# A change to a kernel

A Trainium2 kernel in raw Bass. Each change is traced through the code before it is run; then its result is given, and at the end why.

## The inputs

The reference program's inputs, by name, type and shape:

~~~text
x: float32 [50000, 160]
src: int32 [50000]
dst: int32 [50000]
edge_attr_32: float32 [50000, 32]
node_vec1: float32 [50000, 1]
L0_gnn_W1: float32 [64, 8, 64]
L0_gnn_W2: float32 [32, 8, 64]
L0_gnn_W3: float32 [64, 8, 32]
L0_gnn_W4: float32 [32, 8, 32]
L0_gnn_Wm: float32 [160, 160]
L0_gnn_bm: float32 [160]
L0_gnn_Wu: float32 [320, 160]
L0_gnn_bu: float32 [160]
~~~

## The kernel

This version passes the check below.

~~~python
from contextlib import ExitStack
import concourse.bass as bass
from concourse import mybir
F32 = mybir.dt.float32
BF16 = mybir.dt.bfloat16
I32 = mybir.dt.int32
U32 = mybir.dt.uint32
ALU = mybir.AluOpType
ACT = mybir.ActivationFunctionType
P = 128
TILES = 4
M1 = 4
M2 = 8
GE = P * TILES
D = 160
NS, NV, DE = 64, 32, 32
NQ = 12
NPROD = 22
USES = 7
EPS = 1e-5
def shift(group, by, m=M1):
    j, u = group
    return j + (u + by) // m, (u + by) % m
def number(group, m=M1):
    return group[0] * m + group[1]
def at_least(group, least, m=M1):
    return not isinstance(group[0], int) or number(group, m) >= least
def run_slots(engine, slot, first, last, loop_from, loop_to, m=M1):
    assert loop_from % m == 0 and loop_to % m == 0
    for s in range(first, loop_from):
        slot((s // m, s % m))
    with engine.Fori(loop_from // m, loop_to // m) as j:
        for u in range(m):
            slot((j, u))
    for s in range(loop_to, last):
        slot((s // m, s % m))
def build(nc, x, x_t, dst_idx, src_idx, src_row, edge_attr, w1, w2, w3, w4, wm_t, wu, bu, ident, select,
          sum_select, lower, trash, out):
    n_nodes = x.shape[0]
    n_groups = dst_idx.shape[0]
    n_rows = (n_nodes + 2 * P - 1) // P * P
    full = n_nodes // GE
    rest = (n_nodes - full * GE) // TILES
    n_out = full + (rest > 0)
    assert rest * TILES + full * GE == n_nodes
    agg = nc.dram_tensor("agg", [n_rows, D], F32, kind="Internal").ap()
    with ExitStack() as ctx:
        def sb(name, shape, dt=F32):
            return ctx.enter_context(nc.sbuf_tensor(name, shape, dt))
        def two(name, shape, dt=F32):
            return [sb(f"{name}{u}", shape, dt) for u in range(2)]
        def sem(name):
            return ctx.enter_context(nc.semaphore(name))
        ident_sb = sb("ident_sb", [P, P])
        ident_bf = sb("ident_bf", [P, P], BF16)
        select_sb = sb("select_sb", [3 * DE, NQ * P], BF16)
        sum_sb = sb("sum_sb", [P, NV])
        lower_sb = sb("lower_sb", [P, P])
        trash_sb = sb("trash_sb", [P, TILES])
        ones_bf = sb("ones_bf", [P, 1], BF16)
        w1_sb = sb("w1_sb", [P, 4, NS])
        w2_sb = sb("w2_sb", [P, 2, NS])
        w3_sb = sb("w3_sb", [P, P])
        w4_sb = sb("w4_sb", [P, 2, NV])
        wc_s = sb("wc_s", [P, D])
        wc_v = sb("wc_v", [97, D])
        wux_a = sb("wux_a", [P, D])
        wux_b = sb("wux_b", [P, TILES, D])
        SET_ROWS = 7
        start_rows = sb("start_rows", [P, SET_ROWS * D])
        dst_sb = [sb(f"dst_sb{u}", [P, TILES], I32) for u in range(M1)]
        src_sb = [sb(f"src_sb{u}", [P, TILES], I32) for u in range(M1)]
        row_sb = [sb(f"row_sb{u}", [P, TILES, P], I32) for u in range(M1)]
        e_sb = [sb(f"e_sb{u}", [P, TILES, DE]) for u in range(M1)]
        e_low = sb("e_low", [P, TILES, DE])
        e3 = two("e3", [P, TILES, 3, DE], BF16)
        xg = two("xg", [P, TILES, D])
        spread = sb("spread", [P, TILES, 4, P])
        eT = two("eT", [3 * DE, GE], BF16)
        XY = two("XY", [P, 6, GE])
        prod = two("prod", [P, NPROD, GE])
        S_sb = two("S_sb", [P, GE])
        V_sb = two("V_sb", [97, GE])
        same = two("same", [P, TILES, P])
        same_low = two("same_low", [P, TILES, P], BF16)
        msg = two("msg", [P, TILES, D])
        summed = [sb(f"summed{u}", [P, 2, 2 * D + 2]) for u in range(M1)]
        to_trash = sb("to_trash", [P, TILES])
        moved = sb("moved", [P, TILES])
        row_idx = [sb(f"row_idx{u}", [P, TILES], I32) for u in range(M1)]
        stage = prod[0][:, :, :].rearrange("p n e -> p (n e)")
        wm_a, wm_b = stage[:, 0:225], stage[0:32, 225:450]
        wu2_a, wu2_b = stage[:, 450:610], stage[0:32, 610:770]
        wux_st = stage[:, 770:930]
        select_st = stage[0:3 * DE, 1024:1024 + NQ * P]
        nodes = prod[0][:, :, :].rearrange("p n e -> p (n e)")
        nodes2 = prod[1][:, :, :].rearrange("p n e -> p (n e)")
        an = [nodes[:, b * 640:(b + 1) * 640] for b in range(4)]
        yn = [nodes[:, (4 + b) * 640:(5 + b) * 640] for b in range(4)]
        on = [nodes[:, (8 + b) * 640:(9 + b) * 640] for b in range(4)]
        xT = [nodes2[:, b * 640:(b + 1) * 640] for b in range(M2)]
        stats = two("stats", [P, TILES, 6])
        mv = two("mv", [P, TILES, 2])
        eps_sb = sb("eps_sb", [P, 1])
        std = two("std", [P, TILES])
        rstd = two("rstd", [P, TILES])
        shift_n = two("shift_n", [P, TILES])
        ps = ctx.enter_context(nc.psum_tensor("ps", [P, 8, 512], F32))
        M_BANK, S_BANK, V_BANK, T_BANK, E_BANK = 0, 2, 3, 4, 6
        msg_ps = ps[:, M_BANK:M_BANK + 2, 0:2 * D]
        sum_ps = ps[:, M_BANK:M_BANK + 2, 0:2 * D + 2]
        consts_in = sem("consts_in")
        start_rows_in = sem("start_rows_in")
        table_set = [sem(f"table_set{u}") for u in range(3)]
        dst_e_in = [sem(f"dst_e_in{u}") for u in range(M1)]
        src_in = [sem(f"src_in{u}") for u in range(M1)]
        x_gathered = [sem(f"x_gathered{u}") for u in range(M1)]
        scattered = sem("scattered")
        xT_in = [sem(f"xT_in{b}") for b in range(M2)]
        agg_in = [sem(f"agg_in{b}") for b in range(M2)]
        nodes_out = [sem(f"nodes_out{b}") for b in range(M2)]
        e_rests = sem("e_rests")
        parts_added_pool = sem("parts_added_pool")
        same_low_done = sem("same_low_done")
        pool_passed = sem("pool_passed")
        wc_ready = sem("wc_ready")
        t_ready = sem("t_ready")
        e_ready = sem("e_ready")
        S_ready = sem("S_ready")
        V_ready = sem("V_ready")
        msg_ready = sem("msg_ready")
        summed_ready = sem("summed_ready")
        upd_ready = sem("upd_ready")
        x_spread = sem("x_spread")
        e_rounded = sem("e_rounded")
        scaled = sem("scaled")
        t_free = sem("t_free")
        S_copied = sem("S_copied")
        V_copied = sem("V_copied")
        msg_copied = sem("msg_copied")
        summed_copied = sem("summed_copied")
        std_done = sem("std_done")
        normed = sem("normed")
        setup_done = sem("setup_done")
        wc_copied = sem("wc_copied")
        multiplied = sem("multiplied")
        parts_added_dve = sem("parts_added_dve")
        same_done = sem("same_done")
        idx_step = sem("idx_step")
        ln_step = sem("ln_step")
        dve_passed = sem("dve_passed")
        rstd_step = sem("rstd_step")
        LN = 9
        CONSTS = 18
        STEADY = 20
        AHEAD = M2 - 1
        PIECES = n_rows // P // SET_ROWS
        DVE_SETUP = 14
        def hold(engine, passed):
            engine.sem_inc(passed, 1)
        block = ctx.enter_context(nc.Block())
        @block.sync
        def _(sp):
            def load_dst_e(g):
                if at_least(g, 4):
                    sp.wait_ge(x_gathered[g[1]], g[0] * 64)
                    sp.wait_ge(e_rests, number(g) * 2 - 6)
                sp.dma_start(dst_sb[g[1]][:, :], dst_idx[number(g), :, :]).then_inc(dst_e_in[g[1]], 16)
                sp.dma_start(e_sb[g[1]][:, :, :], edge_attr[number(g), :, :, :]).then_inc(dst_e_in[g[1]], 16)
            def start_table(k):
                if k >= 3:
                    sp.wait_ge(table_set[k % 3], 16 * (k // 3))
                sp.dma_start(agg.rearrange("(p k r) d -> p k (r d)", p=P, r=SET_ROWS)[:, k, :],
                             start_rows[:, :]).then_inc(table_set[k % 3], 16)
            def load_src(g):
                if at_least(g, 4):
                    sp.wait_ge(idx_step, number(g) * 3 - 9)
                sp.dma_start(src_sb[g[1]][:, :], src_idx[number(g), :, :]).then_inc(src_in[g[1]], 16)
                sp.dma_start(row_sb[g[1]][:, :, :],
                             src_row[number(g), :, :].to_broadcast([P, GE])
                             .rearrange("p (s e) -> p s e", s=TILES)).then_inc(src_in[g[1]], 16)
            def slot(s):
                if not isinstance(s[0], int) or 0 <= number(s) + 5 < n_groups:
                    load_dst_e(shift(s, 5))
                if not isinstance(s[0], int) or 0 <= number(s) < n_groups:
                    load_src(s)
                if isinstance(s[0], int) and number(s) < 5:
                    for k in range(PIECES * (number(s) + 1) // 6, PIECES * (number(s) + 2) // 6):
                        start_table(k)
            load_dst_e((0, 0))
            load_dst_e((0, 1))
            sp.dma_start(start_rows[:, :].rearrange("p (r d) -> p r d", r=SET_ROWS),
                         bu.unsqueeze(0).to_broadcast([P, SET_ROWS, D])).then_inc(start_rows_in, 16)
            for to, frm in (
                (select_st, select), (wm_a, wm_t[0:P, :]), (wm_b, wm_t[P:D, :]),
                (wu2_a, wu[D:D + P, :]), (wu2_b, wu[D + P:2 * D, :]),
                (ident_sb[:, :], ident), (sum_sb[:, :], sum_select), (lower_sb[:, :], lower),
                (trash_sb[:, :], trash), (wux_a[:, :], wu[0:P, :]),
                *((wux_st[32 * q:32 * q + 32, :], wu[P:D, :]) for q in range(TILES)), (w3_sb[:, :], w3), (w4_sb[:, :, :], w4),
            ):
                sp.dma_start(to, frm).then_inc(consts_in, 16)
            sp.dma_start(w1_sb[:, :, :], w1).then_inc(consts_in, 16)
            sp.dma_start(w2_sb[:, :, :], w2).then_inc(consts_in, 16)
            load_dst_e((0, 2))
            load_dst_e((0, 3))
            sp.wait_ge(start_rows_in, 16)
            run_slots(sp, slot, -1, n_groups, 8, (n_groups - 5) // M1 * M1)
            def load_xT(c):
                if at_least(c, M2, M2):
                    sp.wait_ge(upd_ready, number(c, M2) - M2 + 1)
                sp.dma_start(xT[c[1]], x_t[number(c, M2), :, :]).then_inc(xT_in[c[1]], 16)
            def load_agg(c):
                if at_least(c, 4, M2):
                    sp.wait_ge(ln_step, number(c, M2) * LN - 4 * LN + 1)
                parts = rest if isinstance(c[0], int) and number(c, M2) == full else P
                sp.dma_start(an[c[1] % 4][0:parts, :],
                             agg[bass.ds(number(c, M2) * GE, parts * TILES), :].rearrange("(p s) d -> p (s d)", s=TILES)
                             ).then_inc(agg_in[c[1]], 16)
            sp.wait_ge(S_ready, n_groups)
            sp.wait_ge(V_ready, n_groups)
            for b in range(AHEAD):
                load_xT((0, b))
            sp.wait_ge(scattered, 16 * TILES * n_groups)
            def node_slot(c):
                load_agg(c)
                if not isinstance(c[0], int) or number(c, M2) + AHEAD < n_out:
                    load_xT(shift(c, AHEAD, M2))
            run_slots(sp, node_slot, 0, n_out, M2, (full - AHEAD) // M2 * M2, M2)
        @block.gpsimd
        def _(pool):
            def gather(g, q):
                if q == 0:
                    pool.wait_ge(dst_e_in[g[1]], g[0] * 32 + 32)
                    if at_least(g, 2):
                        pool.wait_ge(x_spread, number(g) * 4 - 4)
                hold(pool, pool_passed)
                nc.gpsimd.indirect_dma_start(
                    xg[g[1] % 2][:, q, :], None, x,
                    bass.IndirectOffsetOnAxis(dst_sb[g[1]][:, q:q + 1].bitcast(U32), 0)
                ).then_inc(x_gathered[g[1]], 16)
            def e_rest(g, step):
                pool.wait_ge(e_rounded, number(g) * 2 + step + 1)
                high, mid, low = (e3[g[1] % 2][:, :, k, :] for k in range(3))
                if step == 0:
                    if at_least(g, 1):
                        pool.wait_ge(e_rests, number(g) * 2)
                    nc.gpsimd.tensor_tensor(e_low[:, :, :], e_sb[g[1]][:, :, :], high, ALU.subtract).then_inc(e_rests, 1)
                else:
                    pool.wait_ge(e_rests, number(g) * 2 + 1)
                    nc.gpsimd.tensor_tensor(low, e_low[:, :, :], mid, ALU.subtract).then_inc(e_rests, 1)
            def add_parts(g, step):
                if step == 0:
                    pool.wait_ge(multiplied, number(g) * NQ + NQ + 2)
                else:
                    pool.wait_ge(parts_added_pool, number(g) * 2 + 1)
                total = prod[g[1] % 2][:, 16, :]
                nc.gpsimd.tensor_tensor(total, total, prod[g[1] % 2][:, 18 + 2 * step, :],
                                        ALU.add).then_inc(parts_added_pool, 1)
            def mask_same(g):
                if not at_least(g, 1):
                    pool.wait_ge(consts_in, 16 * CONSTS)
                pool.wait_ge(same_done, number(g) + 1)
                if at_least(g, 2):
                    pool.wait_ge(summed_ready, number(g) - 1)
                nc.gpsimd.tensor_tensor(same_low[g[1] % 2][:, :, :], same[g[1] % 2][:, :, :],
                                        lower_sb[:, :].unsqueeze(1).to_broadcast([P, TILES, P]),
                                        ALU.mult).then_inc(same_low_done, 1)
            def scatter(g, q):
                if q == 0:
                    pool.wait_ge(summed_copied, number(g) + 1)
                    pool.wait_ge(idx_step, number(g) * 3 + 3)
                if at_least(g, 1) or q:
                    pool.wait_ge(scattered, number(g) * 64 + q * 16)
                else:
                    for u in range(3):
                        pool.wait_ge(table_set[u], 16 * ((PIECES - u + 2) // 3))
                hold(pool, pool_passed)
                nc.gpsimd.indirect_dma_start(
                    agg, bass.IndirectOffsetOnAxis(row_idx[g[1]][:, q:q + 1].bitcast(U32), 0),
                    summed[g[1]][:, q // 2, q % 2 * D:(q % 2 + 1) * D], None, compute_op=ALU.add).then_inc(scattered, 16)
            def first_tile(n):
                return max(0, min(TILES * (n - 3), 19 * (n - 5) // 4 - 2))
            assert first_tile(STEADY) == TILES * (STEADY - 3)
            def slot(s):
                live = lambda d: not isinstance(s[0], int) or 0 <= number(s) + d < n_groups
                if isinstance(s[0], int) and number(s) < STEADY:
                    tiles = [((t // TILES // M1, t // TILES % M1), t % TILES)
                             for t in range(first_tile(number(s)), first_tile(number(s) + 1))]
                    split = 0 if number(s) == 5 else TILES
                else:
                    split = TILES
                    tiles = [(shift(s, -3), q) for q in range(TILES)] if live(-3) else []
                for q in range(TILES):
                    for tile in tiles[:split][q:q + 1]:
                        scatter(*tile)
                    if live(2):
                        gather(shift(s, 2), q)
                    if q < 2 and live(-1):
                        add_parts(shift(s, -1), q)
                    if q == 2 and live(-1):
                        mask_same(shift(s, -1))
                    if q % 2 == 1 and live(2):
                        e_rest(shift(s, 2), q // 2)
                for tile in tiles[split:]:
                    scatter(*tile)
            run_slots(pool, slot, -2, n_groups + 3, STEADY, (n_groups - 2) // M1 * M1)
            def node_slot(c):
                n = number(c, M2)
                parts = rest if isinstance(n, int) and n == full else P
                pool.wait_ge(normed, n + 1)
                hold(pool, pool_passed)
                pool.dma_start(out[bass.ds(n * GE, parts * TILES), :].rearrange("(p s) d -> p (s d)", s=TILES),
                               on[c[1] % 4][0:parts, :]).then_inc(nodes_out[c[1]], 16)
            run_slots(pool, node_slot, 0, n_out, M2, full // M2 * M2, M2)
            for b in range(M2):
                pool.wait_ge(nodes_out[b], 16 * ((n_out - b + M2 - 1) // M2))
        @block.scalar
        def _(act):
            act.wait_ge(consts_in, 16 * CONSTS)
            half = 0.5 ** 0.5
            nc.scalar.mul(w1_sb[:, :, :], w1_sb[:, :, :], half / (64 * 8) ** 0.5).then_inc(scaled, 1)
            nc.scalar.mul(w2_sb[:, :, :], w2_sb[:, :, :], half / (3 * 32 * 8) ** 0.5).then_inc(scaled, 1)
            nc.scalar.mul(w3_sb[:, :], w3_sb[:, :], half / (64 * 8) ** 0.5).then_inc(scaled, 1)
            nc.scalar.mul(w4_sb[:, :, :], w4_sb[:, :, :], half / (32 * 8) ** 0.5).then_inc(scaled, 1)
            act.sem_inc(t_free, 2)
            def spread_x(g, k):
                if k == 0:
                    act.wait_ge(x_gathered[g[1]], g[0] * 64 + 64)
                    if at_least(g, 1):
                        act.wait_ge(t_ready, number(g) * USES - USES + 5)
                    frm = xg[g[1] % 2][:, :, 0:NS].unsqueeze(2).to_broadcast([P, TILES, 2, NS])
                    to = spread[:, :, 0, :].rearrange("p q (r a) -> p q r a", r=2)
                else:
                    frm = xg[g[1] % 2][:, :, NS + k - 1:D:3].unsqueeze(2).to_broadcast([P, TILES, 4, NV])
                    to = spread[:, :, k, :].rearrange("p q (r a) -> p q r a", r=4)
                nc.scalar.activation(to, frm, ACT.Copy).then_inc(x_spread, 1)
            def evacuate(g, k):
                if k == 0 and at_least(g, 2):
                    act.wait_ge(multiplied, number(g) * NQ - NQ + 2)
                act.wait_ge(t_ready, number(g) * USES + k + 1)
                bank = ps[:, T_BANK + (g[1] * USES + k) % 2, :]
                if k == 0:
                    to, frm = eT[g[1] % 2][:, :], bank.bitcast(BF16)[0:3 * DE, 0:GE]
                else:
                    to, frm = XY[g[1] % 2][:, k - 1, :], bank
                nc.scalar.activation(to, frm, ACT.Copy).then_inc(t_free, 1)
            def round_e(g, step):
                if step == 0:
                    act.wait_ge(dst_e_in[g[1]], g[0] * 32 + 32)
                    if at_least(g, 2):
                        act.wait_ge(t_ready, number(g) * USES - 2 * USES + 1)
                else:
                    act.wait_ge(e_rests, number(g) * 2 + 1)
                nc.scalar.activation(e3[g[1] % 2][:, :, step, :], (e_low if step else e_sb[g[1]])[:, :, :],
                                     ACT.Copy).then_inc(e_rounded, 1)
            def copy_S(g):
                act.wait_ge(S_ready, number(g) + 1)
                if at_least(g, 2):
                    act.wait_ge(msg_ready, number(g) - 1)
                nc.scalar.activation(S_sb[g[1] % 2][:, :], ps[:, S_BANK, :], ACT.Copy).then_inc(S_copied, 1)
            def copy_V(g):
                act.wait_ge(V_ready, number(g) + 1)
                if at_least(g, 2):
                    act.wait_ge(msg_ready, number(g) - 1)
                nc.scalar.activation(V_sb[g[1] % 2][0:96, :], ps[0:96, V_BANK, :], ACT.Copy).then_inc(V_copied, 1)
            def copy_msg(g):
                act.wait_ge(msg_ready, number(g) + 1)
                if at_least(g, 2):
                    act.wait_ge(summed_ready, number(g) - 1)
                nc.scalar.activation(msg[g[1] % 2][:, :, :].rearrange("p (a b) d -> p a (b d)", a=2), msg_ps,
                                     ACT.Copy).then_inc(msg_copied, 1)
            def copy_summed(g):
                act.wait_ge(summed_ready, number(g) + 1)
                if at_least(g, 4):
                    act.wait_ge(scattered, number(g) * 64 - 192)
                nc.scalar.activation(summed[g[1]][:, :, :], sum_ps, ACT.Copy).then_inc(summed_copied, 1)
            def slot(s):
                live = lambda d: not isinstance(s[0], int) or 0 <= number(s) + d < n_groups
                if live(0):
                    for k in range(4, 7):
                        evacuate(s, k)
                if live(2):
                    round_e(shift(s, 2), 0)
                if live(1):
                    evacuate(shift(s, 1), 0)
                    for k in range(2):
                        spread_x(shift(s, 1), k)
                if live(-2):
                    copy_msg(shift(s, -2))
                if live(1):
                    for k in range(2, 4):
                        spread_x(shift(s, 1), k)
                if live(-2):
                    copy_summed(shift(s, -2))
                if live(2):
                    round_e(shift(s, 2), 1)
                if live(1):
                    evacuate(shift(s, 1), 1)
                if live(-1):
                    copy_V(shift(s, -1))
                if live(1):
                    evacuate(shift(s, 1), 2)
                    evacuate(shift(s, 1), 3)
                if live(-1):
                    copy_S(shift(s, -1))
            run_slots(act, slot, -2, n_groups + 2, 8, (n_groups - 2) // M1 * M1)
            def node_slot(c):
                n, v = number(c, M2), c[1] % 2
                if at_least(c, 1, M2):
                    d = shift(c, -1, M2)
                    m, b = number(d, M2), d[1] % 4
                    parts = rest if isinstance(m, int) and m == full else P
                    act.wait_ge(rstd_step, m * 2 + 2)
                    if at_least(d, 4, M2):
                        stored = shift(d, -4, M2)
                        act.wait_ge(nodes_out[stored[1]], stored[0] * 16 + 16)
                    for q in range(TILES):
                        last = nc.scalar.activation(on[b][0:parts, q * D:(q + 1) * D], yn[b][0:parts, q * D:(q + 1) * D],
                                                    ACT.Identity, bias=shift_n[b % 2][0:parts, q:q + 1],
                                                    scale=rstd[b % 2][0:parts, q:q + 1])
                    last.then_inc(normed, 1)
                if not isinstance(n, int) or n < n_out:
                    parts = rest if isinstance(n, int) and n == full else P
                    act.wait_ge(ln_step, n * LN + LN)
                    if at_least(c, 2, M2):
                        act.wait_ge(rstd_step, n * 2 - 2)
                    nc.scalar.activation(std[v][0:parts], mv[v][0:parts, :, 1], ACT.Sqrt,
                                         bias=eps_sb[0:parts, :]).then_inc(std_done, 1)
            run_slots(act, node_slot, 0, n_out + 1, M2, full // M2 * M2, M2)
        @block.vector
        def _(dve):
            nc.vector.memset(ones_bf[:, :], 1.0).then_inc(setup_done, 1)
            nc.vector.memset(eps_sb[:, :], EPS).then_inc(setup_done, 1)
            for u in range(2):
                nc.vector.memset(V_sb[u][96:97, :], 1.0).then_inc(setup_done, 1)
            dve.wait_ge(consts_in, 16 * CONSTS)
            nc.vector.tensor_copy(ident_bf[:, :], ident_sb[:, :]).then_inc(setup_done, 1)
            nc.vector.tensor_copy(select_sb[:, :], select_st).then_inc(setup_done, 1)
            nc.vector.scalar_tensor_tensor(wux_a[:, 0:P], ident_sb[:, :], 2.0, wux_a[:, 0:P],
                                           ALU.mult, ALU.add).then_inc(setup_done, 1)
            nc.vector.memset(wux_b[:, :, :], 0.0).then_inc(setup_done, 1)
            nc.vector.scalar_tensor_tensor(wux_st[:, P:D], sum_sb[:, :], 2.0, wux_st[:, P:D],
                                           ALU.mult, ALU.add).then_inc(setup_done, 1)
            dve.wait_ge(setup_done, 9)
            for q in range(TILES):
                rows = slice(32 * q, 32 * q + 32)
                nc.vector.tensor_copy(wux_b[rows, q, :], wux_st[rows, :]).then_inc(setup_done, 1)
            dve.wait_ge(wc_ready, 1)
            nc.vector.tensor_copy(wc_s[:, :], ps[:, M_BANK, 0:D]).then_inc(wc_copied, 1)
            nc.vector.tensor_copy(wc_v[:, :], ps[0:97, M_BANK + 1, 0:D]).then_inc(wc_copied, 1)
            dve.wait_ge(setup_done, DVE_SETUP - 1)
            nc.vector.memset(to_trash[:, :], 0.0).then_inc(setup_done, 1)
            dve.sem_inc(multiplied, 2)
            def multiply(g, q):
                if q == 0:
                    if at_least(g, 2):
                        dve.wait_ge(S_ready, number(g) - 1)
                        dve.wait_ge(V_ready, number(g) - 1)
                    dve.wait_ge(t_free, number(g) * USES + 4)
                if q == 4:
                    dve.wait_ge(t_free, number(g) * USES + 7)
                if q == 6:
                    dve.wait_ge(t_free, number(g) * USES + 9)
                dve.wait_ge(e_ready, number(g) * NQ + q + 1)
                tiles = XY[g[1] % 2]
                if q < 4:
                    count, first, frm = 1, q, tiles[:, 0:1, :]
                elif q < 6:
                    count, first, frm = 3, 4 + 3 * (q - 4), tiles[:, 1:4, :]
                else:
                    fours, i = divmod(q - 6, 3)
                    step = 4 + fours - (1 + i)
                    count, first, frm = 2, 10 + 2 * (q - 6), tiles[:, 1 + i:4 + fours + 1:step, :]
                edge = ps[:, E_BANK + q % 2, :].unsqueeze(1).to_broadcast([P, count, GE])
                nc.vector.tensor_tensor(prod[g[1] % 2][:, first:first + count, :], frm, edge,
                                        ALU.mult).then_inc(multiplied, 1)
            def add_parts(g, step):
                if step == 0:
                    dve.wait_ge(multiplied, number(g) * NQ + 9 + 2)
                else:
                    dve.wait_ge(parts_added_dve, number(g) * 2 + 1)
                total = prod[g[1] % 2][:, 10, :]
                nc.vector.tensor_tensor(total, total, prod[g[1] % 2][:, 12 + 2 * step, :],
                                        ALU.add).then_inc(parts_added_dve, 1)
            def find_same(g):
                dve.wait_ge(src_in[g[1]], g[0] * 32 + 32)
                if at_least(g, 2):
                    dve.wait_ge(summed_ready, number(g) - 1)
                nc.vector.tensor_tensor(same[g[1] % 2][:, :, :], row_sb[g[1]][:, :, :],
                                        src_sb[g[1]][:, :].unsqueeze(2).to_broadcast([P, TILES, P]),
                                        ALU.is_equal).then_inc(same_done, 1)
            def rows(g, step):
                n = number(g)
                if step == 1:
                    dve.wait_ge(idx_step, n * 3 + 1)
                    dve.wait_ge(summed_copied, n + 1)
                    nc.vector.scalar_tensor_tensor(moved[:, :].rearrange("p (a b) -> p a b", a=2),
                                                   summed[g[1]][:, :, 2 * D:2 * D + 2], 1.0,
                                                   to_trash[:, :].rearrange("p (a b) -> p a b", a=2),
                                                   ALU.min, ALU.mult).then_inc(idx_step, 1)
                    return
                if step == 2:
                    dve.wait_ge(idx_step, n * 3 + 2)
                    if at_least(g, 4):
                        dve.wait_ge(scattered, n * 64 - 192)
                    nc.vector.tensor_tensor(row_idx[g[1]][:, :], moved[:, :], src_sb[g[1]][:, :],
                                            ALU.add).then_inc(idx_step, 1)
                    return
                if at_least(g, 1):
                    dve.wait_ge(idx_step, n * 3)
                dve.wait_ge(src_in[g[1]], g[0] * 32 + 32)
                nc.vector.tensor_tensor(to_trash[:, :], trash_sb[:, :], src_sb[g[1]][:, :],
                                        ALU.subtract).then_inc(idx_step, 1)
            dve.wait_ge(setup_done, DVE_SETUP)
            def slot(s):
                live = lambda d: not isinstance(s[0], int) or 0 <= number(s) + d < n_groups
                for q in range(NQ):
                    if q in (1, 6) and live(-1):
                        add_parts(shift(s, -1), q // 6)
                    if q == 3 and live(-1):
                        find_same(shift(s, -1))
                    if q in (3, 9, 11) and live(-2):
                        rows(shift(s, -2), (3, 9, 11).index(q))
                    if live(0):
                        multiply(s, q)
            run_slots(dve, slot, 0, n_groups + 2, 8, n_groups // M1 * M1)
            def node_slot(c):
                n, b, v = number(c, M2), c[1] % 4, c[1] % 2
                parts = rest if isinstance(n, int) and n == full else P
                y, st, m = yn[b][0:parts], stats[v][0:parts], mv[v][0:parts]
                if not isinstance(n, int) or n < n_out:
                    dve.wait_ge(upd_ready, n + 1)
                    dve.wait_ge(agg_in[c[1]], c[0] * 16 + 16)
                    if at_least(c, 4, M2):
                        dve.wait_ge(normed, n - 3)
                    nc.vector.tensor_tensor(y.rearrange("p (a e) -> p a e", a=2),
                                            ps[0:parts, 2 * b:2 * b + 2, 0:2 * D],
                                            an[b][0:parts].rearrange("p (a e) -> p a e", a=2),
                                            ALU.add).then_inc(ln_step, 1)
                if at_least(c, 1, M2):
                    d = shift(c, -1, M2)
                    k, w = number(d, M2), d[1] % 2
                    some = rest if isinstance(k, int) and k == full else P
                    dve.wait_ge(std_done, k + 1)
                    if at_least(d, 2, M2):
                        dve.wait_ge(normed, k - 1)
                    nc.vector.reciprocal(rstd[w][0:some], std[w][0:some]).then_inc(rstd_step, 1)
                    dve.wait_ge(rstd_step, k * 2 + 1)
                    nc.vector.scalar_tensor_tensor(shift_n[w][0:some], mv[w][0:some, :, 0], -1.0,
                                                   rstd[w][0:some], ALU.mult, ALU.mult).then_inc(rstd_step, 1)
                if not isinstance(n, int) or n < n_out:
                    dve.wait_ge(ln_step, n * LN + 1)
                    for q in range(TILES):
                        nc.vector.bn_stats(st[:, q, :], y[:, q * D:(q + 1) * D]).then_inc(ln_step, 1)
                    if at_least(c, 2, M2):
                        dve.wait_ge(rstd_step, n * 2 - 2)
                    for q in range(TILES):
                        dve.wait_ge(ln_step, n * LN + 2 + q)
                        hold(dve, dve_passed)
                        nc.vector.bn_aggr(m[:, q, :], st[:, q, :]).then_inc(ln_step, 1)
            run_slots(dve, node_slot, 0, n_out + 1, M2, full // M2 * M2, M2)
        @block.tensor
        def _(pe):
            pe.wait_ge(consts_in, 16 * CONSTS)
            nc.tensor.matmul(ps[:, M_BANK, 0:D], wm_a[:, 0:P], wu2_a, start=True, stop=False)
            nc.tensor.matmul(ps[:, M_BANK, 0:D], wm_b[:, 0:P], wu2_b, start=False, stop=True)
            nc.tensor.matmul(ps[0:97, M_BANK + 1, 0:D], wm_a[:, P:225], wu2_a, start=True, stop=False)
            nc.tensor.matmul(ps[0:97, M_BANK + 1, 0:D], wm_b[:, P:225], wu2_b, start=False,
                             stop=True).then_inc(wc_ready, 1)
            pe.wait_ge(wc_copied, 2)
            pe.wait_ge(setup_done, DVE_SETUP)
            pe.wait_ge(scaled, 4)
            def bank_free(g, k):
                pe.wait_ge(t_free, number(g) * USES + k + 1)
            def transpose_x(g, k):
                pe.wait_ge(x_spread, number(g) * 4 + k + 1)
                bank_free(g, k + 1)
                for q in range(TILES):
                    last = nc.tensor.transpose(ps[:, T_BANK + (g[1] * USES + k + 1) % 2, q * P:(q + 1) * P],
                                               spread[:, q, k, :], ident_sb[:, :])
                last.then_inc(t_ready, 1)
            def transpose_e(g):
                pe.wait_ge(e_rests, number(g) * 2 + 2)
                bank_free(g, 0)
                bank = ps[:, T_BANK + g[1] * USES % 2, :].bitcast(BF16)
                for q in range(TILES):
                    last = nc.tensor.transpose(bank[0:3 * DE, q * P:(q + 1) * P],
                                               e3[g[1] % 2][:, q, :, :].rearrange("p k c -> p (k c)"), ident_bf[:, :])
                last.then_inc(t_ready, 1)
            def times_w3(g, h):
                bank_free(g, 5 + h)
                nc.tensor.matmul(ps[:, T_BANK + (g[1] * USES + 5 + h) % 2, :], w3_sb[64 * h:64 * h + 64, :],
                                 XY[g[1] % 2][64 * h:64 * h + 64, 0, :], start=True, stop=True).then_inc(t_ready, 1)
            def replicate(g, q):
                if q == 0:
                    pe.wait_ge(t_free, number(g) * USES + 3)
                pe.wait_ge(multiplied, number(g) * NQ + q + 1)
                nc.tensor.matmul(ps[:, E_BANK + q % 2, :], select_sb[:, q * P:(q + 1) * P], eT[g[1] % 2][:, :],
                                 start=True, stop=True).then_inc(e_ready, 1)
            def contract(g, n):
                if n == 0:
                    pe.wait_ge(multiplied, number(g) * NQ + NQ + 2)
                    if at_least(g, 1):
                        pe.wait_ge(V_copied, number(g))
                        pe.wait_ge(S_copied, number(g))
                if n == 4:
                    pe.wait_ge(parts_added_dve, number(g) * 2 + 2)
                    pe.wait_ge(parts_added_pool, number(g) * 2 + 2)
                def scalars(quarter, k, half, start, stop):
                    tile, w = (k, w1_sb[:, k, :]) if k < 4 else (10 + 6 * (k - 4), w2_sb[:, k - 4, :])
                    return nc.tensor.matmul(ps[32 * quarter:32 * quarter + 32, S_BANK, :], w[:, 32 * half:32 * half + 32],
                                            prod[g[1] % 2][:, tile, :], start=start, stop=stop)
                for i in range(3):
                    if n >= 4:
                        scalars(i, 3 * (n - 4) + i, 1, n == 4, n == 5)
                        continue
                    tile, w = (4 + 3 * n + i, w4_sb[:, n, :]) if n < 2 else (11 + 2 * (3 * (n - 2) + i), sum_sb[:, :])
                    vectors = nc.tensor.matmul(ps[32 * i:32 * i + 32, V_BANK, :], w, prod[g[1] % 2][:, tile, :],
                                               start=n == 0, stop=n == 3)
                if n == 3:
                    vectors.then_inc(V_ready, 1)
                last = scalars(3, n, 0, n == 0, n == 5)
                if n == 5:
                    last.then_inc(S_ready, 1)
            def messages(g, first):
                pe.wait_ge(S_copied, number(g) + 1)
                pe.wait_ge(V_copied, number(g) + 1)
                if at_least(g, 1):
                    pe.wait_ge(summed_copied, number(g))
                for q in (first, first + 1):
                    to = msg_ps[:, q // 2, q % 2 * D:(q % 2 + 1) * D]
                    nc.tensor.matmul(to, S_sb[g[1] % 2][:, q * P:(q + 1) * P], wc_s[:, :], start=True, stop=False)
                    last = nc.tensor.matmul(to, V_sb[g[1] % 2][:, q * P:(q + 1) * P], wc_v[:, :], start=False, stop=True)
                if first:
                    last.then_inc(msg_ready, 1)
            def sum_same(g):
                pe.wait_ge(msg_copied, number(g) + 1)
                pe.wait_ge(same_done, number(g) + 1)
                pe.wait_ge(same_low_done, number(g) + 1)
                for q in range(TILES):
                    nc.tensor.matmul(msg_ps[:, q // 2, q % 2 * D:(q % 2 + 1) * D], same[g[1] % 2][:, q, :],
                                     msg[g[1] % 2][:, q, :], start=True, stop=True)
                for q in range(TILES):
                    last = nc.tensor.matmul(sum_ps[:, q // 2, 2 * D + q % 2:2 * D + q % 2 + 1], same_low[g[1] % 2][:, q, :], ones_bf[:, :],
                                            start=True, stop=True)
                last.then_inc(summed_ready, 1)
            def slot(s):
                live = lambda d: not isinstance(s[0], int) or 0 <= number(s) + d < n_groups
                before, two_before, after = shift(s, -1), shift(s, -2), shift(s, 1)
                for q in range(NQ):
                    if live(0):
                        replicate(s, q)
                    if q == 0 and live(0):
                        transpose_x(s, 3)
                    if q < 2 and live(0):
                        times_w3(s, q)
                    if live(-2):
                        if q in (2, 4):
                            messages(two_before, q - 2)
                        if q == 6:
                            sum_same(two_before)
                    if live(1):
                        if q == 3:
                            transpose_e(after)
                        if q == 10:
                            transpose_x(after, 1)
                            transpose_x(after, 2)
                    if live(-1) and q in (4, 5, 7, 8, 9, 10):
                        contract(before, (4, 5, 7, 8, 9, 10).index(q))
                    if live(1) and q == 7:
                        transpose_x(after, 0)
            run_slots(pe, slot, -1, n_groups + 2, 8, (n_groups - 1) // M1 * M1)
            pe.wait_ge(summed_copied, n_groups)
            def node_slot(c):
                b = c[1] % 4
                pe.wait_ge(xT_in[c[1]], c[0] * 16 + 16)
                if at_least(c, 4, M2):
                    pe.wait_ge(ln_step, number(c, M2) * LN - 4 * LN + 1)
                for q in range(TILES):
                    to = ps[:, 2 * b + q // 2, q % 2 * D:(q % 2 + 1) * D]
                    nc.tensor.matmul(to, xT[c[1]][:, q * P:(q + 1) * P], wux_a[:, :], start=True, stop=False)
                    last = nc.tensor.matmul(to, xT[c[1]][:, TILES * P:TILES * D], wux_b[:, q, :],
                                            start=False, stop=True)
                last.then_inc(upd_ready, 1)
            run_slots(pe, node_slot, 0, n_out, M2, full // M2 * M2, M2)
def constants(n_nodes):
    import numpy as np
    r = np.arange(P)
    component = np.zeros((NQ, P), np.int64)
    for k in range(4):
        component[k] = 2 * k + r // 64
    for f in range(2):
        component[4 + f] = 4 * f + r // 32
        for i in range(3):
            component[6 + 3 * f + i] = 8 + 3 * (4 * f + r // 32) + i
    select = (np.arange(3 * DE)[:, None] % DE == component.reshape(1, -1)).astype(np.float32)
    sum_select = (r[:, None] % NV == np.arange(NV)[None, :]).astype(np.float32)
    lower = (r[:, None] < r[None, :]).astype(np.float32)
    trash = np.repeat((n_nodes + r)[:, None], TILES, 1).astype(np.float32)
    return {"ident": np.eye(P, dtype=np.float32), "select": select, "sum_select": sum_select,
            "lower": lower, "trash": trash}
def kernel(x, src, dst, edge_attr_32, node_vec1, L0_gnn_W1, L0_gnn_W2, L0_gnn_W3, L0_gnn_W4,
           L0_gnn_Wm, L0_gnn_bm, L0_gnn_Wu, L0_gnn_bu):
    import numpy as np
    import concourse.bacc as bacc
    from concourse.bass_utils import run_bass_kernel_spmd
    x, src, dst, e = (np.asarray(a) for a in (x, src, dst, edge_attr_32))
    W1, W2, W3, W4, Wm, bm, Wu, bu = (np.asarray(a) for a in (
        L0_gnn_W1, L0_gnn_W2, L0_gnn_W3, L0_gnn_W4, L0_gnn_Wm, L0_gnn_bm, L0_gnn_Wu, L0_gnn_bu))
    n_nodes, n_edges = x.shape[0], src.shape[0]
    groups = (n_edges + GE - 1) // GE
    pad = groups * GE - n_edges
    src_p = np.concatenate([src, np.full(pad, n_nodes, src.dtype)])
    dst_p = np.concatenate([dst, np.zeros(pad, dst.dtype)])
    e_p = np.concatenate([e, np.zeros((pad, DE), e.dtype)])
    vec = 64 + 3 * np.arange(NV)[None, :] + np.arange(3)[:, None]
    rows = np.concatenate([Wm[32:64]] * 3 + [Wm[0:32], Wm[vec.reshape(-1)], bm[None, :]])
    node_groups = (n_nodes + GE - 1) // GE
    x_p = np.concatenate([x, np.zeros((node_groups * GE - n_nodes, D), x.dtype)]
                         ).reshape(node_groups, P, TILES, D)
    arrays = {
        "x": x,
        "x_t": np.concatenate([
            x_p[..., :P].transpose(0, 3, 2, 1).reshape(node_groups, P, GE),
            x_p[..., P:].transpose(0, 2, 3, 1).reshape(node_groups, P, P)], axis=2),
        "dst_idx": dst_p.reshape(groups, P, TILES),
        "src_idx": src_p.reshape(groups, P, TILES),
        "src_row": src_p.reshape(groups, P, TILES).transpose(0, 2, 1).reshape(groups, 1, GE),
        "edge_attr": e_p.reshape(groups, P, TILES, DE),
        "w1": W1.transpose(1, 0, 2).reshape(4, P, NS).transpose(1, 0, 2),
        "w2": W2.transpose(1, 0, 2).reshape(2, P, NS).transpose(1, 0, 2),
        "w3": W3.reshape(64, 2, P).transpose(1, 0, 2).reshape(P, P),
        "w4": W4.transpose(1, 0, 2).reshape(2, P, NV).transpose(1, 0, 2),
        "wm_t": rows.T,
        "wu": Wu,
        "bu": bu.reshape(1, D),
        **constants(n_nodes),
    }
    nc = bacc.Bacc("TRN2", target_bir_lowering=False, num_devices=1)
    feeds, aps = {}, []
    for name, a in arrays.items():
        a = np.ascontiguousarray(a)
        feeds[f"in_{name}"] = a
        aps.append(nc.dram_tensor(f"in_{name}", a.shape, mybir.dt.from_np(a.dtype), kind="ExternalInput").ap())
    out = nc.dram_tensor("out", [n_nodes, D], F32, kind="ExternalOutput").ap()
    build(nc, *aps, out)
    result = run_bass_kernel_spmd(nc, [feeds], core_ids=[0])
    return result.results[0]["out"]
~~~

## The check

Each version is built for the chip and then run in the instruction-level simulator with its race detector on. The run must end, and the outputs must be finite and agree with the reference within bounds. A version can fail by a data race, a semaphore race, a deadlock, NaN or inf, wrong values, a read of memory that it has not written, or a refusal by the build. The simulator fills memory that was never written with NaN and refuses most reads of bytes that still belong to an earlier tile. The race detector takes semaphore waits and drains, with what follows from them, as order. Queue order serves between TensorE's matmuls and transposes, except in the row-tile case below; on another engine it does not order a compute instruction's write after an earlier compute instruction's read, whatever the distance. It also counts as data races, when nothing orders them, two engines on one PSUM bank and 32-partition quadrant, reads included; two matmuls from different row tiles of one tiling mode into one bank and quadrant; and two Pool instructions in which different Q7 cores both read or both write the same 16 partitions, the cores being counted from each operand's start partition. A wait on an engine's compute instruction covers its earlier compute instructions. Most reads of SBUF or PSUM bytes last written under another tensor's name are refused, padding included.

## Change 1, to the kernel above

~~~diff
--- before.py
+++ after.py
@@ -270,7 +270,7 @@
                     pool.wait_ge(summed_copied, number(g) + 1)
                     pool.wait_ge(idx_step, number(g) * 3 + 3)
                 if at_least(g, 1) or q:
-                    pool.wait_ge(scattered, number(g) * 64 + q * 16)
+                    pool.wait_ge(scattered, number(g) * 64 + q // 2 * 32)
                 else:
                     for u in range(3):
                         pool.wait_ge(table_set[u], 16 * ((PIECES - u + 2) // 3))
~~~

### Trace

1. The diff has one hunk, in `scatter(g, q)` on the Pool queue. The wait before the indirect DMA changes from `number(g) * 64 + q * 16` to `number(g) * 64 + q // 2 * 32`. It touches semaphore `scattered` and, through it, the order of the accumulating writes into DRAM tensor `agg`. Buffers `summed` and `row_idx`, all shapes and all increments stay as they were.

2. The values follow by hand. For g = 0, q = 0 takes the `else` arm and waits on `table_set`. Then q = 1 waits for 0, q = 2 for 32 and q = 3 for 32. For g = 1 the four waits are 64, 64, 96, 96. For g = 20 they are 1280, 1280, 1312, 1312. The last group, L, has 64L, 64L, 64L+32, 64L+32. Each DMA adds 16 on completion, so before q = 1 of group g the semaphore needs only the 4g DMAs of earlier groups. The q = 0 DMA of the same group is not covered. Likewise q = 3 does not cover q = 2.

3. Could the start table be written late against q = 1 of group 0? The q = 0 call waits for all three `table_set` semaphores on the same sequencer before it issues, and q = 1 follows it there. The initial rows of `agg` are therefore complete for both, and this suspicion closes.

4. Can `scattered` be met by a mixture of increments? At q = 2 exactly two DMAs beyond 64g have been issued, worth 32 together. The wait at 64g+32 needs both in full. At q = 0 of g+1 the wait is 64(g+1), and exactly four more have been issued by then. Each threshold equals everything issued so far, so partial completions cannot stand in for one another. The wait at q = 1 equals a total already confirmed at q = 0 of the same group, or 0 for g = 0.

5. The outside waiters are `copy_summed` and `rows` step 2, with `scattered >= 64n - 192`, and SP with `16 * TILES * n_groups`. For n = 4 the value is 64. No DMA of group 1 is issued before 64 is reached, so 64 means that all four DMAs of group 0 landed. Reuse of `summed[0]` and `row_idx[0]` is covered, and the load of `agg` waits for the full total. No new deadlock appears either, since every threshold is lower than or equal to its earlier value.

6. Do q = 0 and q = 1 of one group touch the same bytes of `agg`? The destination is `agg` at rows `row_idx[g][:, q]`, with `compute_op=ALU.add`. `same` is built per tile from `row_sb[:, q, :]` against `src_sb[:, q]`, and `same_low` counts earlier partitions in that same tile. Thus duplicates are removed inside one tile q only. Nothing compares tile 0 with tile 1.

7. The host layout is `src_p.reshape(groups, P, TILES)`, so edge 4p goes to tile 0 and edge 4p+1 to tile 1. If both edges share a source node, both tiles hold that row. Moved duplicates go to `trash_sb`, which is `n_nodes + r` repeated for all four tiles. A partition whose rows are duplicates in both tiles writes the same trash row twice. Padding edges in the last group also all name row `n_nodes`. Across many groups such overlap is all but sure, sorted sources or not.

8. Does anything else order the two DMAs? Between them on the Pool stand `hold(pool, pool_passed)`, a gather, and perhaps `add_parts` or `e_rest`. The `gather` waits, `dst_e_in` and `x_spread`, stand only at its q = 0 and concern other traffic. `add_parts` waits on `multiplied` or `parts_added_pool`, and `e_rest` on `e_rounded` or `e_rests`. None follows from completion of scatter q = 0. The drained group in slot 5 and the prologue issue tiles even closer together.

9. Does one queue order them? The Trainium skill's DMA page says that two DMAs on the same engine and queue are not ordered in completion, and that an accumulate reads its destination and writes it later, so another accumulate landing in between is lost. It asks for a wait on the earlier DMA's semaphore. The new q = 1 and q = 3 waits drop exactly that.

10. Weighing: the pairs (q = 0, q = 1) and (q = 2, q = 3) of every group are unordered read-modify-writes of `agg`, starting with group 0. Semaphore counting stays sound, and so do reuse, bounds and legality. Lost additions could give wrong values, yet the missing order exists on every schedule and should be met first by the race detector. The forecast is a data race on `agg`. What remains uncertain is whether overlapping accumulating DMAs are tracked by row, in which case the data must collide, as step 7 expects.

Verdict before the run: it fails with a data race (chance of passing: 5 in 100).

### Result

The version failed with a data race.

~~~text
RaceCondition: Single-core race (core 0)
READ(agg) without proper synchronization with prior op WRITE(agg) that updates scattered to 208, but this READ only waited on scattered >= 192. Both are SDMA packets (numbered per (queue, engine) ring, over the whole run, in the order their producers registered them): prior is packet #52 on SWDGE queue 0 (qPoolDynamic) engine 10; current is packet #54 on SWDGE queue 0 (qPoolDynamic) engine 10: same ring (engine 10), but no packet from #52 up to (not including) #54 carries DMB, and a bit on the later packet itself orders nothing before it. Remedy: DMB on the earlier packet (or one between them) [cut]
Prior Instruction I-1029 :  PL DMACopy out=[dt.float32@agg_set:[[160, 50176], [1, 160]]] in=[dt.float32@summed3_set:[[644, 128], [1, 160]], dt.uint32@row_idx3_set:[[4, 128], [1, 1]], R[Pool_last_index_1027]] queue=qPoolDynamic mode=Copy oob_is_err=True cce_op=AluOpType.add single_packet=False ant_dge_precooked=False  update:S[scattered]+=16
Current Instruction I-1042 :  PL DMACopy out=[dt.float32@agg_set:[[160, 50176], [1, 160]]] in=[dt.float32@summed3_set+160:[[644, 128], [1, 160]], dt.uint32@row_idx3_set+1:[[4, 128], [1, 1]], R[Pool_last_index_1040]] queue=qPoolDynamic mode=Copy oob_is_err=True cce_op=AluOpType.add single_packet=False ant_dge_precooked=False  update:S[scattered]+=16
~~~

## Trying a fix

Steps 6 to 10 found this fault. The prior write, I-1029, is group 3's q = 0 scatter, which raises `scattered` to 208; I-1042, q = 1, reads `agg` after only 192. Pairs may overlap only on separate tables, so odd tiles need their own.

~~~diff
--- before.py
+++ after.py
@@ -45,4 +45,5 @@
     assert rest * TILES + full * GE == n_nodes
     agg = nc.dram_tensor("agg", [n_rows, D], F32, kind="Internal").ap()
+    agg_odd = nc.dram_tensor("agg_odd", [n_rows, D], F32, kind="Internal").ap()
     with ExitStack() as ctx:
         def sb(name, shape, dt=F32):
@@ -99,4 +100,5 @@
         yn = [nodes[:, (4 + b) * 640:(5 + b) * 640] for b in range(4)]
         on = [nodes[:, (8 + b) * 640:(9 + b) * 640] for b in range(4)]
+        bn = [nodes[:, (12 + b) * 640:(13 + b) * 640] for b in range(4)]
         xT = [nodes2[:, b * 640:(b + 1) * 640] for b in range(M2)]
         stats = two("stats", [P, TILES, 6])
@@ -119,4 +121,5 @@
         xT_in = [sem(f"xT_in{b}") for b in range(M2)]
         agg_in = [sem(f"agg_in{b}") for b in range(M2)]
+        agg_joined = sem("agg_joined")
         nodes_out = [sem(f"nodes_out{b}") for b in range(M2)]
         e_rests = sem("e_rests")
@@ -155,5 +158,5 @@
         STEADY = 20
         AHEAD = M2 - 1
-        PIECES = n_rows // P // SET_ROWS
+        PIECES = 2 * (n_rows // P // SET_ROWS)
         DVE_SETUP = 14
         def hold(engine, passed):
@@ -171,5 +174,6 @@
                 if k >= 3:
                     sp.wait_ge(table_set[k % 3], 16 * (k // 3))
-                sp.dma_start(agg.rearrange("(p k r) d -> p k (r d)", p=P, r=SET_ROWS)[:, k, :],
+                table = (agg, agg_odd)[k // (PIECES // 2)]
+                sp.dma_start(table.rearrange("(p k r) d -> p k (r d)", p=P, r=SET_ROWS)[:, k % (PIECES // 2), :],
                              start_rows[:, :]).then_inc(table_set[k % 3], 16)
             def load_src(g):
@@ -214,7 +218,8 @@
                     sp.wait_ge(ln_step, number(c, M2) * LN - 4 * LN + 1)
                 parts = rest if isinstance(c[0], int) and number(c, M2) == full else P
-                sp.dma_start(an[c[1] % 4][0:parts, :],
-                             agg[bass.ds(number(c, M2) * GE, parts * TILES), :].rearrange("(p s) d -> p (s d)", s=TILES)
-                             ).then_inc(agg_in[c[1]], 16)
+                for to, table in ((an, agg), (bn, agg_odd)):
+                    sp.dma_start(to[c[1] % 4][0:parts, :],
+                                 table[bass.ds(number(c, M2) * GE, parts * TILES), :].rearrange("(p s) d -> p (s d)", s=TILES)
+                                 ).then_inc(agg_in[c[1]], 16)
             sp.wait_ge(S_ready, n_groups)
             sp.wait_ge(V_ready, n_groups)
@@ -277,5 +282,5 @@
                 hold(pool, pool_passed)
                 nc.gpsimd.indirect_dma_start(
-                    agg, bass.IndirectOffsetOnAxis(row_idx[g[1]][:, q:q + 1].bitcast(U32), 0),
+                    (agg, agg_odd)[q % 2], bass.IndirectOffsetOnAxis(row_idx[g[1]][:, q:q + 1].bitcast(U32), 0),
                     summed[g[1]][:, q // 2, q % 2 * D:(q % 2 + 1) * D], None, compute_op=ALU.add).then_inc(scattered, 16)
             def first_tile(n):
@@ -531,5 +536,8 @@
                 if not isinstance(n, int) or n < n_out:
                     dve.wait_ge(upd_ready, n + 1)
-                    dve.wait_ge(agg_in[c[1]], c[0] * 16 + 16)
+                    dve.wait_ge(agg_in[c[1]], c[0] * 32 + 32)
+                    nc.vector.tensor_tensor(an[b][0:parts], an[b][0:parts], bn[b][0:parts],
+                                            ALU.add).then_inc(agg_joined, 1)
+                    dve.wait_ge(agg_joined, n + 1)
                     if at_least(c, 4, M2):
                         dve.wait_ge(normed, n - 3)
@@ -734,5 +742,5 @@
         "wm_t": rows.T,
         "wu": Wu,
-        "bu": bu.reshape(1, D),
+        "bu": (bu * 0.5).reshape(1, D),
         **constants(n_nodes),
     }
~~~

Tiles 0 and 1, like 2 and 3, now add into different tables; each table's next add waits for its last. Both tables start at half of `bu`, so their sum restores it. `bn` ends at column 10240 of 11264, and `agg_in` counts 32 per use. Risks are the doubled start fill on SP, the extra semaphore and loop registers, and a check that prepares `bu` itself. None looks likely to break the run. Chance of passing: 82 in 100.

The patched version passed the check.

The run confirms that pairs may stay in flight with odd tiles adding into `agg_odd`; the patched version was not run on a chip. The patch cures the fault and keeps the loosened wait, at the price of a second table, fill and load, and a vector add. No hunk was tested alone. "Pairs may overlap only on separate tables" is too strong: by the rule disjoint rows in one table would also be safe.

## Why change 1 failed

The deciding rule is in the Trainium skill's DMA page: a later DMA on the same engine and queue may read before an earlier one's write has landed, and another write that lands between an accumulate's read and its write is lost. Before the change, `q * 16` made each scatter after the first wait for the full count of the one just before it.

A chip would likely be harmed too, since tiles 0 and 1 can name one row. Lost sums on a chip were not run.

The trace in hindsight. The forecast was right. Steps 2 and 9 decided it, and both hold: the q = 1 threshold leaves out the q = 0 scatter, and one queue gives no completion order. Three details are wrong or too wide, though none carries the forecast. Step 4's "Each threshold equals everything issued so far" holds only for q = 0 and q = 2, since q = 1 and q = 3 wait for 16 less. Step 7's padding edges all have source `n_nodes`, but within a tile only the first keeps that row, and `rows` moves the later ones to `n_nodes + r`. Step 8's slot 5 issues only tiles 0 and 1 of group 0, not a whole group. Step 8 also leaves `mask_same` out of its list, but its waits do not cover the preceding scatter either. Step 7's claim that overlap is "all but sure" rests, apart from the padding edges of the last group, on input data not printed.

The patched version leaves those thresholds alone and passes, because the two scatters of a pair no longer share a table. The reported pair is in group 3, though group 0 has the same gap.

To carry over. When a wait between an accumulating DMA and another access of the same bytes, in DRAM or SBUF, is loosened, compute the threshold for each DMA and check that it includes the full increment of every earlier DMA on those bytes, or give the DMAs that may overlap disjoint bytes. Where the earlier DMA writes those bytes, neither a shared queue nor duplicate removal inside one tile replaces that wait.
